# A change to a kernel

A Trainium2 kernel in Tile for eight cores. Each change is traced through the code before it is run; then its result is given, and at the end why.

## The inputs

From the reference program:

~~~python
kernel_name = 'mk_adj_resnorm_d2_adj_r2_7364a3'
~~~

The reference program's inputs, by name, type and shape, before any split over the cores:

~~~text
x: bfloat16 [16, 512, 512]
adj: bfloat16 [16, 512, 512]
L0_gnn_Wq: bfloat16 [512, 512]
L0_gnn_Wk: bfloat16 [512, 512]
L0_gnn_Wv: bfloat16 [512, 512]
L0_gnn_Wo: bfloat16 [512, 512]
L1_gnn_router_w: bfloat16 [512, 4]
L1_gnn_router_b: bfloat16 [4]
L1_gnn_expert_w: bfloat16 [4, 512, 512]
L1_gnn_bn_gamma: bfloat16 [4, 512]
L1_gnn_bn_beta: bfloat16 [4, 512]
~~~

## The kernel

This version passes the check below.

~~~python
import concourse.bass as bass
import concourse.replica_groups as rg
from concourse import mybir
from concourse.libnrt import PhysicalAddress
from concourse.masks import make_identity
AF = mybir.ActivationFunctionType
ALU = mybir.AluOpType
AX = mybir.AxisListType
F32 = mybir.dt.float32
BF = mybir.dt.bfloat16
I32 = mybir.dt.int32
ENG = mybir.EngineType
NB = 2
D = 512
C = 4
H = 16
SCALE = 512 ** -0.5
EPS = 1e-5
ALL = ("core_a", "core_b", "hbm")
def input_shard_spec():
    return {"x": (ALL, None, None), "adj": (ALL, None, None)}
def _phys(logical):
    return PhysicalAddress.from_phys(rg.logical_to_physical_core_id(logical, 0))
def _mask(a, b):
    return rg.get_dma_mask_from_physical(a.phys, b.phys)
def kernel(tc, ins, outs):
    nc = tc.nc
    out = outs[0]
    x, adj = ins["x"], ins["adj"]
    PS = bass.MemoryType.PSUM
    from contextlib import ExitStack
    with ExitStack() as st:
        const = st.enter_context(tc.tile_pool(name="const", bufs=1))
        big = st.enter_context(tc.tile_pool(name="big", bufs=1))
        work = st.enter_context(tc.tile_pool(name="work", bufs=6))
        small = st.enter_context(tc.tile_pool(name="small", bufs=8))
        psS = st.enter_context(tc.tile_pool(name="psS", bufs=3, space=PS))
        psM = st.enter_context(tc.tile_pool(name="psM", bufs=2, space=PS))
        nc.scalar.preload_act_table_set("natural_log_exp_and_others")
        def nat(ap):
            return ap.rearrange("(c p) d -> p c d", p=128)
        xn = [big.tile([128, C, D], BF, name=f"xn{b}") for b in range(NB)]
        an = [big.tile([128, C, D], BF, name=f"an{b}", tag=f"an{b}") for b in range(NB)]
        wn = {k: big.tile([128, C, D], BF, name=f"wn_{k}", tag=f"wn_{k}") for k in "qkvo"}
        Wd = {k: nat(ins["L0_gnn_W" + k][:, :]) for k in "qkvo"}
        nc.sync.dma_start(out=xn[0][:], in_=nat(x[0]))
        for k in "qk":
            nc.sync.dma_start(out=wn[k][:, 0:1, :], in_=Wd[k][:, 0:1, :])
        nc.sync.dma_start(out=an[0][:], in_=nat(adj[0]))
        for k in "qk":
            nc.sync.dma_start(out=wn[k][:, 1:C, :], in_=Wd[k][:, 1:C, :])
        nc.sync.dma_start(out=wn["v"][:], in_=Wd["v"])
        nc.sync.dma_start(out=xn[1][:], in_=nat(x[1]))
        nc.sync.dma_start(out=an[1][:], in_=nat(adj[1]))
        nc.sync.dma_start(out=wn["o"][:], in_=Wd["o"])
        ident = const.tile([128, 128], BF, name="ident")
        make_identity(nc, ident[:])
        ones = const.tile([128, D], BF, name="ones")
        nc.vector.memset(ones[:], 1.0)
        rw = const.tile([128, C, 4], BF, name="rw")
        rb = const.tile([128, 4], BF, name="rb")
        gb = const.tile([8, D], BF, name="gb")
        nc.sync.dma_start(out=rw[:], in_=ins["L1_gnn_router_w"].rearrange("(c p) e -> p c e", p=128))
        nc.sync.dma_start(
            out=rb[:], in_=ins["L1_gnn_router_b"].rearrange("(o e) -> o e", o=1).broadcast_to([128, 4]))
        nc.sync.dma_start(out=gb[0:4, :], in_=ins["L1_gnn_bn_gamma"][:, :])
        nc.sync.dma_start(out=gb[4:8, :], in_=ins["L1_gnn_bn_beta"][:, :])
        iota = const.tile([128, 4], F32, name="iota")
        for e in range(4):
            nc.vector.memset(iota[:, e:e + 1], float(e))
        WT = {k: const.tile([128, C, D], BF, name=f"WT_{k}") for k in "qkvo"}
        gbT = const.tile([128, C, 8], F32, name="gbT")
        xT = [big.tile([128, C, D], BF, name=f"xT{b}", tag=f"xT{b}") for b in range(NB)]
        aT = [big.tile([128, C, D], BF, name=f"aT{b}") for b in range(NB)]
        E = [big.tile([128, C, D], BF, name=f"E{b}", tag=f"E{b}") for b in range(NB)]
        QT = [big.tile([128, C, D], BF, name=f"QT{b}", tag=f"QT{b}") for b in range(NB)]
        KT = [big.tile([128, C, D], BF, name=f"KT{b}", tag=f"KT{b}") for b in range(NB)]
        V = [big.tile([128, C, H, 33], BF, name=f"V{b}") for b in range(NB)]
        on = [big.tile([128, C, D], BF, name=f"on{b}", tag="wn_" + "vo"[b]) for b in range(NB)]
        rall = [const.tile([128, C, C, 4], F32, name=f"rall{b}") for b in range(NB)]
        for b in range(NB):
            nc.gpsimd.memset(V[b][:, :, :, 32:33], 1.0)
        oT = [big.tile([128, C, D], BF, name=f"oT{b}") for b in range(NB)]
        x1 = [big.tile([128, C, D], BF, name=f"x1_{b}", tag=f"QT{b}") for b in range(NB)]
        YT = [big.tile([128, C, D], BF, name=f"YT{b}", tag=f"xT{b}") for b in range(NB)]
        gT = [big.tile([128, C, D], BF, name=f"gT{b}", tag=f"an{b}") for b in range(NB)]
        We = [big.tile([128, C, D], BF, name=f"We{b}", tag="wn_" + "qk"[b]) for b in range(NB)]
        NST = 32
        stat = const.tile([128, NST], F32, name="stat")
        nc.vector.memset(stat[:], 0.0)
        oneh = [const.tile([128, 4], F32, name=f"oneh{b}") for b in range(NB)]
        eps = const.tile([128, 1], F32, name="eps")
        nc.vector.memset(eps[:], EPS)
        ones_f = const.tile([128, 128], F32, name="ones_f")
        nc.vector.memset(ones_f[:], 1.0)
        warm = psM.tile([128, D], F32, name="warm", tag="mm")
        for _ in range(9):
            nc.tensor.matmul(warm[:], ones[:, 0:128], ones[:], start=True, stop=True)
        mode = ["S"]
        post = ["v"]
        rot = [0]
        def bank(shape, dt, name):
            rot[0] += 1
            if mode[0] == "S" and rot[0] % 4:
                return psS.tile(shape, dt, name=name, tag="S")
            return psM.tile(shape, dt, name=name, tag="mm")
        def copy(eng, out, in_):
            if eng == "a":
                nc.scalar.copy(out=out, in_=in_)
            else:
                nc.vector.tensor_copy(out=out, in_=in_)
        def t_x(b, kc, eng="v"):
            tp = bank([128, D], BF, "tp")
            for c in range(C):
                nc.tensor.transpose(tp[:, c * 128:(c + 1) * 128], xn[b][:, c, kc * 128:(kc + 1) * 128], ident[:])
            copy(eng, xT[b][:, kc, :], tp[:])
        def t_adj(b, kc):
            tp = bank([128, D], BF, "tp")
            for c in range(C):
                nc.tensor.transpose(tp[:, c * 128:(c + 1) * 128], an[b][:, c, kc * 128:(kc + 1) * 128], ident[:])
            nc.vector.tensor_copy(out=aT[b][:, kc, :], in_=tp[:])
            nc.scalar.activation(E[b][:, kc, :], aT[b][:, kc, :], AF.Exp, scale=2.0)
        def t_w(k, c, eng="v"):
            tp = bank([128, C, 128], BF, "tp")
            for kc in range(C):
                nc.tensor.transpose(tp[:, kc, :], wn[k][:, c, kc * 128:(kc + 1) * 128], ident[:])
            copy(eng, WT[k][:, :, c * 128:(c + 1) * 128], tp[:])
        def p_T(dst, w, b, g, eng="v"):
            ps = bank([128, D], F32, "pj")
            for kc in range(C):
                nc.tensor.matmul(ps[:], WT[w][:, kc, g * 128:(g + 1) * 128], xT[b][:, kc, :],
                                 start=kc == 0, stop=kc == C - 1)
            copy(eng, dst[:, g, :], ps[:])
        def p_V(b, mc):
            ps = bank([128, D], F32, "pj")
            for kc in range(C):
                nc.tensor.matmul(ps[:], xT[b][:, kc, mc * 128:(mc + 1) * 128], WT["v"][:, kc, :],
                                 start=kc == 0, stop=kc == C - 1)
            copy("v", V[b][:, mc, :, 0:32], ps[:].rearrange("p (h d) -> p h d", d=32))
        cnt = [0]
        S_of, P_of = {}, {}
        def emit_S(u):
            b, g, mc = u
            S_of[u] = [psS.tile([128, 2, D], F32, name="S", tag="S") for _ in range(2)]
            for j in range(4):
                nc.tensor.matmul(S_of[u][j // 2][:, j % 2, :], KT[b][32 * j:32 * j + 32, g, mc * 128:(mc + 1) * 128],
                                 QT[b][32 * j:32 * j + 32, g, :], start=True, stop=True, tile_position=(32 * j, 0))
        def emit_exp(u):
            P_of[u] = work.tile([128, C, D], BF, name="P", bufs=7)
            for hf in range(2):
                nc.scalar.activation(P_of[u][:, 2 * hf:2 * hf + 2, :], S_of[u][hf][:], AF.Exp, scale=SCALE)
            del S_of[u]
        def emit_mult(u, hf):
            b, g, mc = u
            np_ = 1 + (mc + 1) % 2
            for eng, j0, j1 in ([(nc.vector, 2, 4)] if hf else [(nc.gpsimd, 0, np_), (nc.vector, np_, 2)]):
                if j0 == j1:
                    continue
                ebc = E[b][:, mc, :].rearrange("p (o n) -> p o n", o=1).broadcast_to([128, j1 - j0, D])
                eng.tensor_tensor(out=P_of[u][:, j0:j1, :], in0=P_of[u][:, j0:j1, :], in1=ebc, op=ALU.mult)
        def emit_PV(b, g, np_):
            os_ps = psM.tile([128, 2, 4, 33], F32, name="os_ps", tag="mm")
            for i in range(2):
                for j in range(4):
                    n0 = (2 * np_ + i) * 128
                    for mc in range(C):
                        nc.tensor.matmul(os_ps[:, i, j, :], P_of[(b, g, mc)][:, j, n0:n0 + 128],
                                         V[b][:, mc, 4 * g + j, :], start=mc == 0, stop=mc == C - 1)
            r = rall[b][:, g, 2 * np_:2 * np_ + 2, :]
            nc.vector.reciprocal(out=r, in_=os_ps[:, :, :, 32])
            nc.vector.tensor_tensor(
                out=on[b][:, 2 * np_:2 * np_ + 2, g * 128:(g + 1) * 128].rearrange("p c (h d) -> p c h d", d=32),
                in0=os_ps[:, :, :, 0:32],
                in1=r.rearrange("p c (h o) -> p c h o", o=1).broadcast_to([128, 2, 4, 32]), op=ALU.mult)
        def t_o(b, g):
            tp = bank([128, D], BF, "tp")
            for c in range(C):
                nc.tensor.transpose(tp[:, c * 128:(c + 1) * 128], on[b][:, c, g * 128:(g + 1) * 128], ident[:])
            copy("v", oT[b][:, g, :], tp[:])
        def ln_bn(src):
            s6 = small.tile([128, 6], F32, name="s6")
            nc.vector.bn_stats(out=s6[:], in_=src)
            mv = small.tile([128, 2], F32, name="mv")
            nc.vector.bn_aggr(out=mv[:], in_=s6[:])
            return mv
        def ln_rs(mv):
            r = small.tile([128, 1], F32, name="rs")
            nc.scalar.activation(r[:], mv[:, 1:2], AF.Ln, bias=eps[:])
            nc.scalar.activation(r[:], r[:], AF.Exp, scale=-0.5)
            return mv, r
        def ln_stats(src):
            return ln_rs(ln_bn(src))
        def ln_apply(dst, src, mvr):
            mv, r = mvr
            nc.vector.tensor_scalar(out=dst, in0=src, scalar1=mv[:, 0:1], scalar2=r[:], op0=ALU.subtract,
                                    op1=ALU.mult)
        z_of = {}
        def oproj(b, c):
            ps = bank([128, D], F32, "z")
            direct = post[0] == "a"
            if direct:
                nc.tensor.matmul(ps[:], ident[:], xn[b][:, c, :], start=True, stop=False)
            for g in range(C):
                nc.tensor.matmul(ps[:], oT[b][:, g, c * 128:(c + 1) * 128], WT["o"][:, g, :],
                                 start=g == 0 and not direct, stop=g == C - 1)
            if direct:
                z_of[b, c] = ps, ln_bn(ps[:])
            else:
                z = work.tile([128, D], BF, name="z", bufs=4)
                nc.vector.tensor_tensor(out=z[:], in0=ps[:], in1=xn[b][:, c, :], op=ALU.add)
                z_of[b, c] = z, ln_bn(z[:])
        def x1_rs(b, c):
            z, mv = z_of[b, c]
            z_of[b, c] = z, ln_rs(mv)
        def ln_apply_act(dst, src, mvr):
            mv, r = mvr
            nm = small.tile([128, 1], F32, name="nm")
            nc.vector.scalar_tensor_tensor(out=nm[:], in0=mv[:, 0:1], scalar=-1.0, in1=r[:], op0=ALU.mult,
                                           op1=ALU.mult)
            nc.scalar.activation(dst, src, AF.Identity, scale=r[:], bias=nm[:])
        def x1_apply(b, c):
            z, mvr = z_of.pop((b, c))
            (ln_apply_act if post[0] == "a" else ln_apply)(x1[b][:, c, :], z[:], mvr)
        def router(b):
            xm_ps = bank([128, C], F32, "xm_ps")
            for kc in range(C):
                for c in range(C):
                    nc.tensor.matmul(xm_ps[:, kc:kc + 1], x1[b][:, c, kc * 128:(kc + 1) * 128], ones[:, 0:1],
                                     start=c == 0, stop=c == C - 1)
            xm = small.tile([128, C], F32, name="xm")
            nc.vector.tensor_scalar(out=xm[:], in0=xm_ps[:], scalar1=1.0 / 512, scalar2=None, op0=ALU.mult)
            xr = small.tile([128, C, 4], F32, name="xr", bufs=2)
            nc.vector.tensor_tensor(out=xr[:], in0=rw[:],
                                    in1=xm[:].rearrange("p (c o) -> p c o", o=1).broadcast_to([128, C, 4]),
                                    op=ALU.mult)
            xs = small.tile([128, 4], F32, name="xs")
            nc.vector.tensor_reduce(out=xs[:], in_=xr[:].rearrange("p c e -> p e c"), axis=AX.X, op=ALU.add)
            return xs
        def router2(b, xs):
            sc_ps = bank([128, 4], F32, "sc_ps")
            nc.tensor.matmul(sc_ps[:], ones_f[:], xs[:], start=True, stop=True)
            sc = small.tile([128, 4], F32, name="sc")
            nc.vector.tensor_tensor(out=sc[:], in0=sc_ps[:], in1=rb[:], op=ALU.add)
            mx = small.tile([128, 1], F32, name="mx")
            nc.vector.tensor_reduce(out=mx[:], in_=sc[:], axis=AX.X, op=ALU.max)
            lt = small.tile([128, 4], F32, name="lt")
            nc.vector.tensor_scalar(out=lt[:], in0=sc[:], scalar1=mx[:], scalar2=100.0, op0=ALU.is_lt, op1=ALU.mult)
            nc.vector.tensor_tensor(out=lt[:], in0=lt[:], in1=iota[:], op=ALU.add)
            idx = stat[:, 16 + b:17 + b]
            nc.vector.tensor_reduce(out=idx, in_=lt[:], axis=AX.X, op=ALU.min)
            nc.vector.tensor_scalar(out=oneh[b][:], in0=iota[:], scalar1=idx, scalar2=None, op0=ALU.is_equal)
            ii = small.tile([1, 1], I32, name="ii")
            nc.vector.tensor_copy(out=ii[:], in_=stat[0:1, 16 + b:17 + b])
            rv = nc.sync.value_load(ii[0:1, 0:1], min_val=0, max_val=3)
            src = ins["L1_gnn_expert_w"].rearrange("e (c p) k -> p e c k", p=128)
            nc.sync.dma_start(out=We[b][:], in_=src[:, bass.ds(rv, 1), :, :].rearrange("p o c k -> p (o c) k"))
        def y_mm(b, kc):
            ps = bank([128, D], F32, "y")
            for c in range(C):
                nc.tensor.matmul(ps[:], x1[b][:, c, kc * 128:(kc + 1) * 128], aT[b][:, c, :],
                                 start=c == 0, stop=c == C - 1)
            copy(post[0], YT[b][:, kc, :], ps[:])
        def yw(b, k):
            ps = bank([128, D], F32, "yw")
            for dc in range(C):
                nc.tensor.matmul(ps[:], We[b][:, dc, k * 128:(k + 1) * 128], YT[b][:, dc, :],
                                 start=dc == 0, stop=dc == C - 1)
            s6 = small.tile([128, 6], F32, name="s6")
            nc.vector.bn_stats(out=s6[:], in_=ps[:])
            mv = small.tile([128, 2], F32, name="mv")
            nc.vector.bn_aggr(out=mv[:], in_=s6[:])
            o = b * 8 + k
            nc.vector.tensor_copy(out=stat[:, o:o + 1], in_=mv[:, 0:1])
            nc.vector.scalar_tensor_tensor(out=stat[:, o + 4:o + 5], in0=mv[:, 0:1], scalar=mv[:, 0:1],
                                           in1=mv[:, 1:2], op0=ALU.mult, op1=ALU.add)
            copy(post[0], gT[b][:, k, :], ps[:])
        def t_gb():
            tpg = bank([128, C, 8], BF, "tpg")
            for kc in range(C):
                nc.tensor.transpose(tpg[:, kc, :], gb[:, kc * 128:(kc + 1) * 128], ident[0:8, 0:8])
            nc.vector.tensor_copy(out=gbT[:], in_=tpg[:])
        jobs, chain = [], []
        done_at = {}
        def job(due, cost, fn, *a):
            jobs.append((due, cost, fn, a))
        def link(name, cost, deps, fn, *a):
            chain.append((name, cost, deps, fn, a))
        def next_link(slot):
            for n, (name, cost, deps, fn, a) in enumerate(chain):
                if all(d in done_at and slot >= done_at[d] + gap for d, gap in deps):
                    del chain[n]
                    fn(*a)
                    done_at[name] = slot
                    return cost
            return None
        def pour(slot, budget):
            while budget > 0:
                cost = next_link(slot)
                if cost is None:
                    if not jobs:
                        break
                    _, cost, fn, a = jobs.pop(0)
                    fn(*a)
                budget -= cost
            return budget
        def pour_due(due):
            while any(d <= due for d, *_ in jobs):
                _, _, fn, a = jobs.pop(0)
                fn(*a)
        TC, MC = 0.35, 1.06
        QKV = {"q": QT, "k": KT}
        job(0, TC, t_adj, 0, 0)
        job(1, TC, t_adj, 0, 1)
        for k in "qk":
            job(2, TC, t_w, k, 1)
        job(3, MC, p_T, QT[0], "q", 0, 1)
        job(2, TC, t_adj, 0, 2)
        job(3, MC, p_T, KT[0], "k", 0, 1)
        job(3, TC, t_adj, 0, 3)
        for c in range(C):
            job(4, TC, t_w, "v", c)
        for mc in range(C):
            if mc < 2:
                job(4, TC, t_w, "qk"[mc], 2)
            job(4, MC, p_V, 0, mc)
        for i, k in enumerate("qk"):
            job(5, MC, p_T, QKV[k][0], k, 0, 2)
            job(9, TC, t_w, k, 3)
        for i, k in enumerate("qk"):
            job(9, MC, p_T, QKV[k][0], k, 0, 3)
            job(12, TC, t_x, 1, 2 * i)
            job(12, TC, t_x, 1, 2 * i + 1)
        for i, k in enumerate("qk"):
            job(13, MC, p_T, QKV[k][1], k, 1, 0)
            job(14 + i, TC, t_adj, 1, i)
        for i in range(C):
            job(19, MC, p_V, 1, i)
            if i < 2:
                job(16 + i, TC, t_adj, 1, 2 + i)
            job(19, TC, t_w, "o", i)
        for g in range(1, C):
            for k in "qk":
                job(13 + 4 * g, MC, p_T, QKV[k][1], k, 1, g)
        job(99, 0.1, t_gb)
        xs_of = {}
        def r1(b):
            xs_of[b] = router(b)
        def r2(b):
            router2(b, xs_of[b])
        for c in range(C):
            link(f"o{c}", MC, [("t3", 1)], oproj, 0, c)
            link(f"rs{c}", 0, [(f"o{c}", 1)], x1_rs, 0, c)
            link(f"ap{c}", 0, [(f"rs{c}", 1)], x1_apply, 0, c)
        link("r1", 0.6, [(f"ap{c}", 1) for c in range(C)], r1, 0)
        for kc in range(C):
            link(f"y{kc}", MC, [("r1", 0)], y_mm, 0, kc)
        chain.insert(-3, ("r2", 0.1, [("r1", 1)], r2, (0,)))
        for k in range(C):
            link(f"yw{k}", MC, [("r2", 2)] + [(f"y{kc}", 1) for kc in range(C)], yw, 0, k)
        chain.sort(key=lambda l: l[1])
        units = [(b, g, mc) for b in range(NB) for g in range(C) for mc in range(C)]
        with tc.manual_schedule(engines={ENG.PE, ENG.Activation, ENG.DVE, ENG.Pool}):
            for kc in range(C):
                t_x(0, kc, "av"[kc % 2])
            for k in "qk":
                t_w(k, 0, "a" if k == "q" else "v")
            p_T(QT[0], "q", 0, 0, "a")
            p_T(KT[0], "k", 0, 0, "v")
            mode[0] = "M"
            emit_S(units[0])
            emit_exp(units[0])
            pv = []
            credit = 0.0
            held = []
            for i, u in enumerate(units):
                b, g, mc = u
                pour_due(i)
                if i + 1 < len(units):
                    emit_S(units[i + 1])
                    emit_exp(units[i + 1])
                emit_mult(u, 0)
                credit = min(credit, 0) + 1.75
                jobs[0:0] = held
                held = []
                if pv:
                    credit = pour(i, credit - 1.2) + 1.2
                    emit_mult(u, 1)
                    pb, pg, ph = pv.pop(0)
                    emit_PV(pb, pg, ph)
                    credit -= 0.8
                    if ph == 1:
                        held = [(99, TC, t_o, (pb, pg))]
                        if pb == 0 and pg == C - 1:
                            done_at["t3"] = i + 1
                    credit = pour(i, credit)
                else:
                    credit = pour(i, credit - 0.8) + 0.8
                    emit_mult(u, 1)
                    credit = pour(i, credit)
                if mc == C - 1:
                    pv += [(b, g, 0), (b, g, 1)]
        with tc.manual_schedule(engines={ENG.PE}):
            mode[0] = "S"
            post[0] = "a"
            jobs[0:0] = held
            slot = len(units)
            for pb, pg, ph in pv:
                emit_PV(pb, pg, ph)
                pour(slot, MC)
                slot += 1
            t_o(1, C - 1)
            pour(slot, MC)
            b = 1
            for c in range(C):
                slot += 1
                oproj(b, c)
                x1_rs(b, c)
                x1_apply(b, c)
                pour(slot, MC)
            while jobs or chain:
                slot += 1
                pour(slot, MC)
            r1(b)
            y_mm(b, 0)
            r2(b)
            for kc in range(1, C):
                y_mm(b, kc)
            for k in range(C):
                yw(b, k)
        groups = [list(range(8))]
        every = const.tile([128, 8, NST], F32, name="every")
        with tc.collective(replica_groups=groups, shared_outs=[every[:]], sems=1) as cc:
            inc = cc.remote_dma_broadcast_einops(every[:], stat[:], remote_sem=cc.sems[0],
                                                 repeat="R p f -> S p R f")
            cc.wait_inc(cc.sems[0], inc, acquire=[every[:]])
        ab = [small.tile([128, 2, C], F32, name=f"ab{b}") for b in range(NB)]
        for b in range(NB):
            ga = small.tile([128, C, 4], F32, name="ga")
            gsel = small.tile([128, 2, C], F32, name="gsel")
            ohb = oneh[b][:].rearrange("p (o e) -> p o e", o=1).broadcast_to([128, C, 4])
            for t in range(2):
                nc.vector.tensor_tensor(out=ga[:], in0=gbT[:, :, 4 * t:4 * t + 4], in1=ohb, op=ALU.mult)
                nc.vector.tensor_reduce(out=gsel[:, t, :], in_=ga[:], axis=AX.X, op=ALU.add)
            w = small.tile([128, 8, 2], F32, name="w")
            nc.vector.tensor_scalar(out=w[:], in0=every[:, :, 16:18], scalar1=stat[:, 16 + b:17 + b], scalar2=None,
                                    op0=ALU.is_equal)
            wc = small.tile([128, 1], F32, name="wc")
            nc.vector.tensor_reduce(out=wc[:], in_=w[:], axis=AX.XY, op=ALU.add)
            nc.vector.tensor_scalar(out=wc[:], in0=wc[:], scalar1=1.0, scalar2=None, op0=ALU.max)
            nc.vector.reciprocal(out=wc[:], in_=wc[:])
            pr = small.tile([128, 8, 2, 8], F32, name="pr", bufs=1)
            nc.vector.tensor_tensor(
                out=pr[:], in0=every[:, :, 0:16].rearrange("p r (b k) -> p r b k", b=2),
                in1=w[:].rearrange("p r (b o) -> p r b o", o=1).broadcast_to([128, 8, 2, 8]), op=ALU.mult)
            sm = small.tile([128, 8], F32, name="sm")
            nc.vector.tensor_reduce(out=sm[:], in_=pr[:].rearrange("p r b k -> p k (r b)"), axis=AX.X, op=ALU.add)
            nc.vector.tensor_scalar(out=sm[:], in0=sm[:], scalar1=wc[:], scalar2=None, op0=ALU.mult)
            va = small.tile([128, C], F32, name="va")
            nc.vector.tensor_tensor(out=va[:], in0=sm[:, 0:4], in1=sm[:, 0:4], op=ALU.mult)
            nc.vector.tensor_tensor(out=va[:], in0=sm[:, 4:8], in1=va[:], op=ALU.subtract)
            nc.scalar.activation(va[:], va[:], AF.Ln, bias=eps[:])
            nc.scalar.activation(va[:], va[:], AF.Exp, scale=-0.5)
            nc.vector.tensor_tensor(out=ab[b][:, 0, :], in0=va[:], in1=gsel[:, 0, :], op=ALU.mult)
            nc.vector.tensor_tensor(out=va[:], in0=sm[:, 0:4], in1=ab[b][:, 0, :], op=ALU.mult)
            nc.vector.tensor_tensor(out=ab[b][:, 1, :], in0=gsel[:, 1, :], in1=va[:], op=ALU.subtract)
        NCH = 8
        fint = [big.tile([128, C, D], BF, name=f"fin{b}", tag=f"KT{b}") for b in range(NB)]
        fin = [fint[i // C][:, i % C, :] for i in range(NCH)]
        recv = [big.tile([128, 7, D], BF, name=f"recv{i}") for i in range(NCH)]
        for b in range(NB):
            yT = big.tile([128, C, D], BF, name="yT", tag=f"E{b}")
            for n0, n1 in ((0, 128), (128, 512)):
                for k in range(C):
                    nc.scalar.activation(yT[:, k, n0:n1], gT[b][:, k, n0:n1], AF.Relu,
                                         scale=ab[b][:, 0, k:k + 1], bias=ab[b][:, 1, k:k + 1])
            for c in range(C):
                ps = bank([128, D], F32, "z2")
                for k in range(C):
                    nc.tensor.matmul(ps[:, k * 128:(k + 1) * 128], yT[:, k, c * 128:(c + 1) * 128], ident[:],
                                     start=k == 0, stop=False)
                nc.tensor.matmul(ps[:], ident[:], x1[b][:, c, :], start=False, stop=True)
                ln_apply(fin[b * C + c], ps[:], ln_stats(ps[:]))
        ov = out.rearrange("(r b) (c p) d -> b c p r d", b=NB, p=128)
        with tc.collective(replica_groups=groups, shared_outs=[r[:] for r in recv], sems=NCH) as cc:
            for arm in tc.SwitchCoreId([ENG.Pool, ENG.SP], n=128):
                r = arm.logical % 8
                root = arm.logical - r
                dst = _phys(root)
                if r == 0:
                    cc.wait_entry_barrier(synchronizes=[])
                    n_inc = sum(_mask(_phys(root + s), dst).bit_count() for s in range(1, 8))
                    for i in range(NCH):
                        b, c = divmod(i, C)
                        nc.sync.dma_start(out=ov[b, c, :, 0, :], in_=fin[i])
                        cc.wait_inc(cc.sems[i], n_inc, acquire=[recv[i][:]])
                        nc.sync.dma_start(out=ov[b, c, :, 1:8, :], in_=recv[i][:])
                else:
                    for i in range(NCH):
                        cc.remote_dma(recv[i][:, r - 1, :], fin[i], remote_sem=cc.sems[i], pid=dst.pnc,
                                      routing_id=dst.rid, dma_engine_mask=_mask(arm.pa, dst))
~~~

## The check

Each version is built for the chip and then run in the instruction-level simulator with its race detector on. The run must end, and the outputs must be finite and agree with the reference within bounds. A version can fail by a data race, a semaphore race, a deadlock, NaN or inf, wrong values, a read of memory that it has not written, or a refusal by the build. The simulator fills memory that was never written with NaN and refuses most reads of bytes that still belong to an earlier tile. Tile gives a tile its slot at its first write; tiles of one tag take their slots in the order in which the code first writes them, while other ready work may be reordered; a deadlock over slots is found when the kernel is built.

## Change 1, to the kernel above

~~~diff
--- before.py
+++ after.py
@@ -109,34 +109,58 @@
                 nc.scalar.copy(out=out, in_=in_)
             else:
                 nc.vector.tensor_copy(out=out, in_=in_)
+        pending = []
+        def flush():
+            while pending:
+                pending.pop(0)[1]()
+        def run(fn, *a):
+            name = fn.__name__
+            b = next((v for v in a if isinstance(v, int)), None)
+            reads, writes = {
+                "t_x": ([], ["xT", b]), "t_w": ([], ["W", a[0]]), "p_V": ([["xT", b], ["W", "v"]], ["V", b]), "emit_PV": ([["V", b]], ["on", b]),
+                "t_o": ([["on", b]], ["oT", b]), "oproj": ([["oT", b], ["W", "o"]], None),
+                "y_mm": ([], ["YT", b]), "yw": ([["YT", b]], None)}.get(name, ([], None)) if a else ([], None)
+            if name == "p_T":
+                reads = [["xT", a[2]], ["W", a[1]]]
+            if any(w in reads for w, _ in pending):
+                flush()
+            after = fn(*a)
+            flush()
+            if after is not None:
+                pending.append((writes, after))
+        def now(fn, *a):
+            run(fn, *a)
+            flush()
         def t_x(b, kc, eng="v"):
             tp = bank([128, D], BF, "tp")
             for c in range(C):
                 nc.tensor.transpose(tp[:, c * 128:(c + 1) * 128], xn[b][:, c, kc * 128:(kc + 1) * 128], ident[:])
-            copy(eng, xT[b][:, kc, :], tp[:])
+            return lambda: copy(eng, xT[b][:, kc, :], tp[:])
         def t_adj(b, kc):
             tp = bank([128, D], BF, "tp")
             for c in range(C):
                 nc.tensor.transpose(tp[:, c * 128:(c + 1) * 128], an[b][:, c, kc * 128:(kc + 1) * 128], ident[:])
-            nc.vector.tensor_copy(out=aT[b][:, kc, :], in_=tp[:])
-            nc.scalar.activation(E[b][:, kc, :], aT[b][:, kc, :], AF.Exp, scale=2.0)
+            def after():
+                nc.vector.tensor_copy(out=aT[b][:, kc, :], in_=tp[:])
+                nc.scalar.activation(E[b][:, kc, :], aT[b][:, kc, :], AF.Exp, scale=2.0)
+            return after
         def t_w(k, c, eng="v"):
             tp = bank([128, C, 128], BF, "tp")
             for kc in range(C):
                 nc.tensor.transpose(tp[:, kc, :], wn[k][:, c, kc * 128:(kc + 1) * 128], ident[:])
-            copy(eng, WT[k][:, :, c * 128:(c + 1) * 128], tp[:])
+            return lambda: copy(eng, WT[k][:, :, c * 128:(c + 1) * 128], tp[:])
         def p_T(dst, w, b, g, eng="v"):
             ps = bank([128, D], F32, "pj")
             for kc in range(C):
                 nc.tensor.matmul(ps[:], WT[w][:, kc, g * 128:(g + 1) * 128], xT[b][:, kc, :],
                                  start=kc == 0, stop=kc == C - 1)
-            copy(eng, dst[:, g, :], ps[:])
+            return lambda: copy(eng, dst[:, g, :], ps[:])
         def p_V(b, mc):
             ps = bank([128, D], F32, "pj")
             for kc in range(C):
                 nc.tensor.matmul(ps[:], xT[b][:, kc, mc * 128:(mc + 1) * 128], WT["v"][:, kc, :],
                                  start=kc == 0, stop=kc == C - 1)
-            copy("v", V[b][:, mc, :, 0:32], ps[:].rearrange("p (h d) -> p h d", d=32))
+            return lambda: copy("v", V[b][:, mc, :, 0:32], ps[:].rearrange("p (h d) -> p h d", d=32))
         cnt = [0]
         S_of, P_of = {}, {}
         def emit_S(u):
@@ -166,17 +190,19 @@
                     for mc in range(C):
                         nc.tensor.matmul(os_ps[:, i, j, :], P_of[(b, g, mc)][:, j, n0:n0 + 128],
                                          V[b][:, mc, 4 * g + j, :], start=mc == 0, stop=mc == C - 1)
-            r = rall[b][:, g, 2 * np_:2 * np_ + 2, :]
-            nc.vector.reciprocal(out=r, in_=os_ps[:, :, :, 32])
-            nc.vector.tensor_tensor(
-                out=on[b][:, 2 * np_:2 * np_ + 2, g * 128:(g + 1) * 128].rearrange("p c (h d) -> p c h d", d=32),
-                in0=os_ps[:, :, :, 0:32],
-                in1=r.rearrange("p c (h o) -> p c h o", o=1).broadcast_to([128, 2, 4, 32]), op=ALU.mult)
+            def after():
+                r = rall[b][:, g, 2 * np_:2 * np_ + 2, :]
+                nc.vector.reciprocal(out=r, in_=os_ps[:, :, :, 32])
+                nc.vector.tensor_tensor(
+                    out=on[b][:, 2 * np_:2 * np_ + 2, g * 128:(g + 1) * 128].rearrange("p c (h d) -> p c h d", d=32),
+                    in0=os_ps[:, :, :, 0:32],
+                    in1=r.rearrange("p c (h o) -> p c h o", o=1).broadcast_to([128, 2, 4, 32]), op=ALU.mult)
+            return after
         def t_o(b, g):
             tp = bank([128, D], BF, "tp")
             for c in range(C):
                 nc.tensor.transpose(tp[:, c * 128:(c + 1) * 128], on[b][:, c, g * 128:(g + 1) * 128], ident[:])
-            copy("v", oT[b][:, g, :], tp[:])
+            return lambda: copy("v", oT[b][:, g, :], tp[:])
         def ln_bn(src):
             s6 = small.tile([128, 6], F32, name="s6")
             nc.vector.bn_stats(out=s6[:], in_=src)
@@ -203,12 +229,14 @@
             for g in range(C):
                 nc.tensor.matmul(ps[:], oT[b][:, g, c * 128:(c + 1) * 128], WT["o"][:, g, :],
                                  start=g == 0 and not direct, stop=g == C - 1)
-            if direct:
-                z_of[b, c] = ps, ln_bn(ps[:])
-            else:
-                z = work.tile([128, D], BF, name="z", bufs=4)
-                nc.vector.tensor_tensor(out=z[:], in0=ps[:], in1=xn[b][:, c, :], op=ALU.add)
-                z_of[b, c] = z, ln_bn(z[:])
+            def after():
+                if direct:
+                    z_of[b, c] = ps, ln_bn(ps[:])
+                else:
+                    z = work.tile([128, D], BF, name="z", bufs=4)
+                    nc.vector.tensor_tensor(out=z[:], in0=ps[:], in1=xn[b][:, c, :], op=ALU.add)
+                    z_of[b, c] = z, ln_bn(z[:])
+            return after
         def x1_rs(b, c):
             z, mv = z_of[b, c]
             z_of[b, c] = z, ln_rs(mv)
@@ -259,21 +287,20 @@
             for c in range(C):
                 nc.tensor.matmul(ps[:], x1[b][:, c, kc * 128:(kc + 1) * 128], aT[b][:, c, :],
                                  start=c == 0, stop=c == C - 1)
-            copy(post[0], YT[b][:, kc, :], ps[:])
+            return lambda: copy(post[0], YT[b][:, kc, :], ps[:])
         def yw(b, k):
             ps = bank([128, D], F32, "yw")
             for dc in range(C):
                 nc.tensor.matmul(ps[:], We[b][:, dc, k * 128:(k + 1) * 128], YT[b][:, dc, :],
                                  start=dc == 0, stop=dc == C - 1)
-            s6 = small.tile([128, 6], F32, name="s6")
-            nc.vector.bn_stats(out=s6[:], in_=ps[:])
-            mv = small.tile([128, 2], F32, name="mv")
-            nc.vector.bn_aggr(out=mv[:], in_=s6[:])
-            o = b * 8 + k
-            nc.vector.tensor_copy(out=stat[:, o:o + 1], in_=mv[:, 0:1])
-            nc.vector.scalar_tensor_tensor(out=stat[:, o + 4:o + 5], in0=mv[:, 0:1], scalar=mv[:, 0:1],
-                                           in1=mv[:, 1:2], op0=ALU.mult, op1=ALU.add)
-            copy(post[0], gT[b][:, k, :], ps[:])
+            def after():
+                mv = ln_bn(ps[:])
+                o = b * 8 + k
+                nc.vector.tensor_copy(out=stat[:, o:o + 1], in_=mv[:, 0:1])
+                nc.vector.scalar_tensor_tensor(out=stat[:, o + 4:o + 5], in0=mv[:, 0:1], scalar=mv[:, 0:1],
+                                               in1=mv[:, 1:2], op0=ALU.mult, op1=ALU.add)
+                copy(post[0], gT[b][:, k, :], ps[:])
+            return after
         def t_gb():
             tpg = bank([128, C, 8], BF, "tpg")
             for kc in range(C):
@@ -289,7 +316,7 @@
             for n, (name, cost, deps, fn, a) in enumerate(chain):
                 if all(d in done_at and slot >= done_at[d] + gap for d, gap in deps):
                     del chain[n]
-                    fn(*a)
+                    run(fn, *a)
                     done_at[name] = slot
                     return cost
             return None
@@ -300,13 +327,13 @@
                     if not jobs:
                         break
                     _, cost, fn, a = jobs.pop(0)
-                    fn(*a)
+                    run(fn, *a)
                 budget -= cost
             return budget
         def pour_due(due):
             while any(d <= due for d, *_ in jobs):
                 _, _, fn, a = jobs.pop(0)
-                fn(*a)
+                run(fn, *a)
         TC, MC = 0.35, 1.06
         QKV = {"q": QT, "k": KT}
         job(0, TC, t_adj, 0, 0)
@@ -361,11 +388,11 @@
         units = [(b, g, mc) for b in range(NB) for g in range(C) for mc in range(C)]
         with tc.manual_schedule(engines={ENG.PE, ENG.Activation, ENG.DVE, ENG.Pool}):
             for kc in range(C):
-                t_x(0, kc, "av"[kc % 2])
+                now(t_x, 0, kc, "av"[kc % 2])
             for k in "qk":
-                t_w(k, 0, "a" if k == "q" else "v")
-            p_T(QT[0], "q", 0, 0, "a")
-            p_T(KT[0], "k", 0, 0, "v")
+                now(t_w, k, 0, "a" if k == "q" else "v")
+            now(p_T, QT[0], "q", 0, 0, "a")
+            now(p_T, KT[0], "k", 0, 0, "v")
             mode[0] = "M"
             emit_S(units[0])
             emit_exp(units[0])
@@ -376,8 +403,11 @@
                 b, g, mc = u
                 pour_due(i)
                 if i + 1 < len(units):
+                    if i % 4 == 3:
+                        flush()
                     emit_S(units[i + 1])
                     emit_exp(units[i + 1])
+                flush()
                 emit_mult(u, 0)
                 credit = min(credit, 0) + 1.75
                 jobs[0:0] = held
@@ -386,12 +416,12 @@
                     credit = pour(i, credit - 1.2) + 1.2
                     emit_mult(u, 1)
                     pb, pg, ph = pv.pop(0)
-                    emit_PV(pb, pg, ph)
+                    run(emit_PV, pb, pg, ph)
                     credit -= 0.8
                     if ph == 1:
                         held = [(99, TC, t_o, (pb, pg))]
                         if pb == 0 and pg == C - 1:
-                            done_at["t3"] = i + 1
+                            done_at["t3"] = i + 2
                     credit = pour(i, credit)
                 else:
                     credit = pour(i, credit - 0.8) + 0.8
@@ -399,21 +429,22 @@
                     credit = pour(i, credit)
                 if mc == C - 1:
                     pv += [(b, g, 0), (b, g, 1)]
+            flush()
         with tc.manual_schedule(engines={ENG.PE}):
             mode[0] = "S"
             post[0] = "a"
             jobs[0:0] = held
             slot = len(units)
             for pb, pg, ph in pv:
-                emit_PV(pb, pg, ph)
+                now(emit_PV, pb, pg, ph)
                 pour(slot, MC)
                 slot += 1
-            t_o(1, C - 1)
+            now(t_o, 1, C - 1)
             pour(slot, MC)
             b = 1
             for c in range(C):
                 slot += 1
-                oproj(b, c)
+                now(oproj, b, c)
                 x1_rs(b, c)
                 x1_apply(b, c)
                 pour(slot, MC)
@@ -421,12 +452,12 @@
                 slot += 1
                 pour(slot, MC)
             r1(b)
-            y_mm(b, 0)
+            now(y_mm, b, 0)
             r2(b)
             for kc in range(1, C):
-                y_mm(b, kc)
+                now(y_mm, b, kc)
             for k in range(C):
-                yw(b, k)
+                now(yw, b, k)
         groups = [list(range(8))]
         every = const.tile([128, 8, NST], F32, name="every")
         with tc.collective(replica_groups=groups, shared_outs=[every[:]], sems=1) as cc:
~~~

### Trace

1. Hunks in order.
 - New `pending`, `flush`, `run`, `now`: a queue of deferred evacuations, with a table of reads and writes keyed by function name.
 - `t_x`, `t_adj`, `t_w`, `p_T`, `p_V`, `emit_PV`, `t_o`, `oproj`, `y_mm`, `yw` now return a closure that reads their PSUM tile (tags "mm"/"S").
 - `yw` takes its statistics through `ln_bn` (tags s6, mv).
 - `next_link`, `pour`, `pour_due` call `run`; the prologue calls `now`.
 - The unit loop gains a `flush()` before `emit_S` when `i % 4 == 3`, one before `emit_mult(u, 0)` and one after the loop; `done_at["t3"]` becomes `i + 2`.
 - The tail block uses `now` for direct calls.

2. Mechanics of `run`. It flushes if a pending write is in `reads`, calls `fn`, flushes the older entry, then appends the new one, so at most one entry is pending. The dict is built eagerly with `a[0]`, and `if a else` covers `t_gb`, whose `a` is empty. For `p_T(QT[0], "q", 0, 1)` the first int is 0, and reads are `["xT", 0]` and `["W", "q"]`, matching what `t_x` and `t_w` register. Closures bind parameters of their own call, so no loop variable is caught late. `post[0]` is read at flush time, but the `flush()` after the loop precedes `post[0] = "a"`, and `direct` is bound at call time.

3. PSUM slots: can two "mm" buffers starve? In mode "M", fn1 writes A; fn2 writes B; A's copy is emitted; fn3's C needs A's slot, whose last access is already earlier in program order. For `r1` or `r2` with A pending, one bank B is taken and read inside the function, then A is flushed. `emit_PV` also goes through `run`. With PE, ACT, DVE and Pool in written order, every wait points backward, so no cycle forms. In the tail, pending X, `xm_ps` and the next bank are nearby rotations, and only every fourth goes to "mm". That suspicion is closed by `flush()` following `after = fn(*a)` directly.

4. QT/KT are not in the write table. Does `emit_S` read a column group before its copy? Unit i+1 opens a new g only when i % 4 == 3. At i=3, `pour_due(3)` runs the g=1 projections, `flush()` emits the last copy, then `emit_S(units[4])`. At i=7, g=2 (due 5); at i=11, g=3 (due 9); at i=15, b=1 g=0 (due 13); at i=27, g=3 (due 25). Trips with `i % 4 != 3` stay in a group already flushed.

5. E is untracked as well. At i=0, `t_adj(0,0)` is pending while unit 1's S and exp are emitted; then `flush()` writes aT and E before `emit_mult(u, 0)`. The same holds at i=3 for row 3. For b=1, rows are due 14, 15, 16, 17 against first uses at 16, 17, 18, 19. `emit_mult(u, 1)` reads the same row. aT is next read by `y_mm`, long after.

6. V, on, oT, W. `emit_PV` first runs at i=4; the p_V jobs are due 4, and the flush precedes it. `t_o` lists `["on", b]`; `oproj` lists oT and W o; `yw` lists YT. A match flushes before the matmuls. P is read on PE inside `emit_PV` itself, so the seven P slots keep their release points.

7. Shared tags. on[0] (wn_v) is first written at i=4 after `t_w("v", c)`, due 4. on[1] (wn_o) comes at i=20 after `t_w("o", i)`, due 19. We[0] (wn_q) follows due 9. YT[0] (xT0) and x1[0] (QT0) come after unit 15's last use. No first write moves before an old read.

8. Python state: `x1_rs` reads `z_of`, now filled only by `oproj`'s closure. Calling `run(x1_rs)` right behind a pending `oproj` of the same c would raise a KeyError, since `run` calls `fn` before the general flush. The link needs slot ≥ done + 1, and each unit passes `flush()` before any `pour`. `pour_due` takes jobs, not links. In the tail, only the `while jobs or chain` loop has no flush between slots, so the question is whether any `o{c}` is left by then.

9. Budget by hand. PV of (0,3,1) is at i=17, so t3 = 19 and o0 may run at 20. `t_o(0,3)` goes to the front of jobs at 18. Carried credit is about -1.06 at worst, so 0.69 remains and `t_o` is poured at 18; no link is ready then to overtake it. With the other jobs about used up, slot 20 gives o0 (0.55 → -0.51, ending -0.11). Slot 21 gives rs0 and o1. Slot 22 gives ap0, rs1, o2, then o3. Slot 23 gives ap1, rs2, rs3; 24 gives ap2, ap3; 25 gives r1, y0; 26 gives r2, y1; 27 gives y2, y3; 28 to 31 give yw0 to yw3. A few leftover jobs shift this little, because links go first. The `o` links end far from the tail, so the KeyError is not met.

10. Can the later t3 starve `t_o(1,1)` or `t_o(1,2)`, leaving oT[1] unwritten when `oproj(1, 0)` reads it? In the count above both remain at 31: yw3 leaves -0.13, then the second pour with 0.67 runs both (0.35 each). If the chain slips a slot, three pours of 1.06 (slots 32, 33, 34) still precede `oproj(b, c)`. A pending `t_o` is caught by `["oT", b]`.

11. Tail. `now(oproj)` flushes before `x1_rs`. `r1(b)` may follow a pending closure of b=0, but it reads only x1[1], already applied. The last `now(yw, b, k)` empties the queue, so stat and gT are written before the collective. In `yw`, `mv` has eight slots, and the first `oproj` group is applied by then. Operands and engines are as before: DVE and ACT read PSUM, and no GpSimd operand moves there.

12. Ordering beyond program order. Tile derives semaphores from recorded accesses, so a later copy is still ordered against the next bank writer. PE and DVE work on different "mm" tiles, and the Trainium skill's PSUM page makes a collision a matter of same bank and quadrant, so the overlap is legal.

13. Weighing: no fault found. The riskiest accesses are `z_of` in `x1_rs`, closed by the gap of one slot plus `flush()` before `emit_mult(u, 0)`, and QT/KT in `emit_S`, closed by `if i % 4 == 3: flush()`. The residual doubt is the hand-counted budget in steps 9 and 10. The forecast is a pass.

Verdict before the run: it passes the check (chance of passing: 90 in 100).

### Result

The version passed the check.

## Why change 1 passed

A near version read memory that it had not written, or went out of bounds:

~~~text
concourse.bass_interp.WorkerFailure: Worker process crashed during simulation: 1 (exit code 1), 2 (exit code 1), 3 (exit code 1), 4 (exit code 1), 5 (exit code 1), 6 (exit code 1), 7 (exit code 1), 8 (exit code 1)
Worker 1 raised RuntimeError: Attempt to read data for sbuf tensor xT1_156 (id: 26) accessed memory that's uninitialized
(The other workers' errors are in this exception's `raised`, and on stderr.)
~~~

From that version to this one:

~~~diff
--- before.py
+++ after.py
@@ -113,10 +113,20 @@
         def flush():
             while pending:
-                pending.pop(0)()
+                pending.pop(0)[1]()
         def run(fn, *a):
+            name = fn.__name__
+            b = next((v for v in a if isinstance(v, int)), None)
+            reads, writes = {
+                "t_x": ([], ["xT", b]), "t_w": ([], ["W", a[0]]), "p_V": ([["xT", b], ["W", "v"]], ["V", b]), "emit_PV": ([["V", b]], ["on", b]),
+                "t_o": ([["on", b]], ["oT", b]), "oproj": ([["oT", b], ["W", "o"]], None),
+                "y_mm": ([], ["YT", b]), "yw": ([["YT", b]], None)}.get(name, ([], None)) if a else ([], None)
+            if name == "p_T":
+                reads = [["xT", a[2]], ["W", a[1]]]
+            if any(w in reads for w, _ in pending):
+                flush()
             after = fn(*a)
             flush()
             if after is not None:
-                pending.append(after)
+                pending.append((writes, after))
         def now(fn, *a):
             run(fn, *a)
~~~

The place most easily broken is a `run` call whose matmuls read what the single pending closure has yet to write. The job list ends one stretch with `t_x(1, 3)` and goes on with `p_T(QT[1], "q", 1, 0)`, which reads all four rows of `xT[1]`. In the near version `run` called `fn(*a)` first and flushed only afterwards. By the budgets the two jobs are poured back to back in slot 7, so the matmul is emitted before the copy into `xT[1][:, 3, :]`. Here Tile derives no dependency on a write not yet issued, so the read meets bytes never written. The message names `xT1_156` but not the reader; by the job order no other reader of `xT[1]` runs while a copy into it is pending.

In this version `t_x` registers `["xT", 1]` and `p_T` sets `reads = [["xT", a[2]], ["W", a[1]]]` with `a[2]` equal to 1. `if any(w in reads for w, _ in pending)` then flushes before the matmul.

QT, KT, E and aT, absent from the table, are kept by the unit loop's flushes: before `emit_S` when `i % 4 == 3`, and before `emit_mult(u, 0)`. The rule, from the code and the message, is that a deferred write must be emitted before its first reader.

On a chip. No chip run of this version is shown, and a pass in the simulator leaves that open.

The trace in hindsight. The deciding step is step 2, which states the flush rule and matches p_T's keys to those of `t_x` and `t_w`. Neither it nor step 6 walks the adjacent pair `t_x(1, 3)`, `p_T(QT[1], ...)`, and step 13 ranks other accesses as riskiest.

Step 5 is false in "The same holds at i=3 for row 3". By the budgets, `t_adj(0, 3)` is poured in slot 2 and flushed behind `t_w("v", 0)`. Had it been pending at i=3, the `i % 4 == 3` flush would precede `emit_S`. The conclusion stands. Step 4 is false in the same way: the g=1 projections are poured in slots 0 and 1 and their copies are out by slot 2, so `pour_due(3)` finds nothing due at i=3. Step 7 is one slot early: `emit_PV` runs at i=4 and i=20, but its deferred writes into `on[0]` and `on[1]` are emitted at i=5 and i=21, still after the old reads.

Step 9 starts slot 20 from an assumed zero carry, which is false: the carry is -0.28, so `o0` takes the budget from 0.27 to -0.79 and the slot ends at -0.39. Recounted from there, the links still fall in the slots that step 9 gives. The pass settles the doubt of steps 9 and 10: neither a missing `z_of` entry nor an unwritten `oT[1]` was met.

To carry over. When PSUM evacuations are deferred behind the next job's matmuls, check for each adjacent pair of jobs that a reader of the deferred destination forces the flush before its own instructions, and that destinations outside the tracking table have a flush of their own.
